# A change to a kernel

A Trainium2 kernel in Tile. Each change is traced through the code before it is run; then its result is given, and at the end why.

## The inputs

The reference program's inputs, by name, type and shape:

~~~text
L0_attn_x: float32 [8, 1024, 256]
L0_attn_W_kv_down: float32 [256, 128]
L0_attn_W_k_up: float32 [128, 256]
L0_attn_W_v_up: float32 [128, 256]
L0_attn_W_q: float32 [256, 256]
L0_attn_W_q_rope: float32 [256, 32]
L0_attn_W_k_rope: float32 [128, 32]
L0_attn_W_o: float32 [256, 256]
L0_ffn_wqkv: float32 [2, 256, 1536]
L0_ffn_q_scale: float32 [2, 64]
L0_ffn_k_scale: float32 [2, 64]
L0_ffn_wo: float32 [2, 512, 256]
L0_ffn_ln_g: float32 [2, 256]
L0_ffn_ln_b: float32 [2, 256]
L0_ffn_w1: float32 [2, 256, 1364]
L0_ffn_b1: float32 [2, 1364]
L0_ffn_w2: float32 [2, 682, 256]
L0_ffn_b2: float32 [2, 256]
~~~

## The kernel

This version passes the check below. Parts that the changes do not touch are left out, as marked.

~~~python
import itertools
import math
from contextlib import ExitStack
import numpy as np
import concourse.bass as bass
import concourse.tile as tile
from concourse import mybir
from concourse._compat import with_exitstack
from concourse.masks import make_identity
F32 = mybir.dt.float32
F32R = mybir.dt.float32r
AF = mybir.ActivationFunctionType
ALU = mybir.AluOpType
AX = mybir.AxisListType
PSUM = bass.MemoryType.PSUM
P = 128
D = 256
T = 1024
NT = T // P
EPS = 1e-5
# ... lines 21 to 26 stand in the diff
SCALE = 1.0 / math.sqrt(HD + DR)
QS = -SCALE
LOW, HIGH = 1e-30, 1e10
TURN = 1e17
DEPTH, HEADS, DH, WINDOW = 2, 8, 64, 128
INNER = HEADS * DH
HID = int(D * 4 * 2 / 3)
HCH = [(i, min(P, HID - i)) for i in range(0, HID, P)]
NHC = len(HCH)
CH = 512
NCH = T // CH
class Evacuate:
    def __init__(self, nc, pattern):
        self.nc, self.pattern, self.n = nc, pattern, 0
    def __call__(self, out, in_):
# ... lines 42 to 45 left out
        else:
            self.nc.scalar.copy(out, in_)
# ... lines 48 to 75 left out
):
    nc = tc.nc
    B = x.shape[0]
    const = ctx.enter_context(tc.tile_pool(name="const", bufs=1))
    dram = ctx.enter_context(tc.tile_pool(name="dram", bufs=1, space=bass.MemoryType.DRAM))
    ident = const.tile([P, P], F32, name="ident")
    make_identity(nc, ident)
    half = const.tile([P, 16], F32, name="half")
    nc.gpsimd.memset(half, -0.5)
    x2d = [dram.tile([P, NT, D], F32, tag=f"x2d{b}", name=f"x2d{b}") for b in range(B)]
# ... lines 86 to 89 left out
    def norm_some(xt, n, dst, off, wide, tag, small, psum, evac, b):
# ... lines 91 to 99 left out
        for g in range(n // 4):
            xn = wide.tile([P, 4, D], F32, tag=tag, name=f"xn{b}_{g}")
            for i in range(4):
                t = 4 * g + i
                nc.vector.tensor_scalar(
                    xn[:, i, :], xt[:, t, :], mv[:, t, 0:1], rstd[:, t : t + 1], ALU.subtract, ALU.mult
                )
            for c in range(2):
                ps = psum.tile([P, 512], F32, tag="mm", name=f"psn{b}_{g}_{c}")
                for i in range(4):
                    nc.tensor.transpose(ps[:, i * P : (i + 1) * P], xn[:, i, c * P : (c + 1) * P], ident)
                evac(dst[:, c, off + g * 512 : off + (g + 1) * 512], ps)
    def mla(ctx: ExitStack, verdict):
        wp = ctx.enter_context(tc.tile_pool(name="w_mla", bufs=1))
        p1 = ctx.enter_context(tc.tile_pool(name="p1", bufs=1))
# ... lines 115 to 117 left out
        late = ctx.enter_context(tc.tile_pool(name="late", bufs=1))
        small = ctx.enter_context(tc.tile_pool(name="small1", bufs=2))
        pscore = ctx.enter_context(tc.tile_pool(name="pscore", bufs=2, space=PSUM))
        pacc = ctx.enter_context(tc.tile_pool(name="pacc", bufs=1, space=PSUM))
        banks = ExitStack()
        psum = banks.enter_context(tc.tile_pool(name="psum1", bufs=2, space=PSUM))
        ctx.callback(banks.close)
        shared = None
        def two_banks(name):
            pool = pscore if shared is None else next(shared)
            return pool.tile([P, 2, 512], F32, tag="sc", name=name)
        def bank(name):
            if shared is None:
                return psum.tile([P, 512], F32, tag="mm", name=name)
            return two_banks(name)[:, 0, :]
        of = (even, odd)
        on_v, on_a = Evacuate(nc, "v"), Evacuate(nc, "a")
        HALF = [slice(n * 512, (n + 1) * 512) for n in range(2)]
# ... lines 136 to 143 left out
        QUARTER = [slice(32 * n, 32 * n + 32) for n in range(4)]
        def times(out, w, rhs, start, stop):
            for four in QUARTER:
                nc.tensor.matmul(out[four], w[:, four], rhs, start=start, stop=stop)
        def flip(out, t):
            nc.tensor.transpose(out, t, ident)
        first = load_x(0)
        wkvd = wp.tile([P, 2, P], F32, name="wkvd")
        nc.scalar.dma_start(wkvd, W_kv_down.rearrange("(c p) d -> p c d", p=P))
        wqrope = wp.tile([P, 2, DR], F32, name="wqrope")
        wkrope = wp.tile([P, DR], F32, name="wkrope")
        nc.scalar.dma_start(wqrope, W_q_rope.rearrange("(c p) d -> p c d", p=P))
        nc.scalar.dma_start(wkrope, W_k_rope)
        tab = wp.tile([P, 2, T], F32, name="tab")
        nc.scalar.dma_start(tab, rope_tab)
        wqnat = wp.tile([P, 2, D], F32, name="wqnat")
        nc.sync.dma_start(wqnat, W_q.rearrange("(c p) d -> p c d", p=P))
        wknat = wp.tile([P, D], F32, name="wknat")
        nc.sync.dma_start(wknat, W_k_up)
        wv = wp.tile([P, D], F32, name="wv")
        nc.sync.dma_start(wv, W_v_up)
        wout = late.tile([P, 2, D], F32, name="wout")
        for e in range(2):
            for r in range(4):
                lo = 32 * r + HD * e
                nc.sync.dma_start(
                    wout[lo : lo + HD],
                    W_o.rearrange("(m e r p) d -> e r p m d", m=2, e=2, r=4)[e, r],
                )
        wqr = wp.tile([P, 2, P], F32, name="wqr")
        wkr = wp.tile([P, 1, P], F32, name="wkr")
        HR = DR // 2
        for dst, src, plain in ((wqr, wqrope, (1, 1, 0, 0)), (wkr, wkrope.unsqueeze(1), (1, 0, 1, 0))):
            for n, same in enumerate(plain):
# ... lines 178 to 192 stand in the diff
        class Batch:
            def __init__(self, b):
                self.b = b
                self.sums, self.q, self.k = {}, {}, {}
            def load(self):
                self.x = load_x(self.b) if self.b else first
            def statistics(self, n, part):
                b = self.b
# ... lines 201 to 219 left out
                self.found.append((shift, rstd))
            def normalise(self, n, part):
                shift, rstd = self.found[n]
                if part == 0:
                    if n == 0:
                        self.xn = []
                    self.xn.append(p1.tile([P, 4, D], F32, tag="xn", name=f"xn{self.b}_{n}", bufs=2))
# ... lines 227 to 232 left out
            def turn(self, n, c):
# ... lines 234 to 236 left out
                ps = bank(f"psn{self.b}_{n}_{c}")
                for i in range(4):
                    flip(ps[:, i * P : (i + 1) * P], self.xn[n][:, i, c * P : (c + 1) * P])
                on_a(self.xnT[:, c, HALF[n]], ps)
            def dense(self, name, ws, rhs, n, c, part):
                first, end = c == 0 and not part, c == len(ws) - 1 and part != 0
                if first:
                    self.sums[name, n] = bank(f"{name}{self.b}_{n}")
                ps = self.sums[name, n]
                cols = slice(0, 512) if part is None else slice(256 * part, 256 * part + 256)
                times(ps[:, cols], ws[c], rhs[c][:, HALF[n]][:, cols], first, end)
                return self.sums.pop((name, n)) if end else None
            def down(self, n, c, part=None):
# ... lines 250 to 252 left out
                if ps is not None:
                    on_a(self.ckvT[:, HALF[n]], ps)
            def rope_q(self, n, c, part=None):
                if n == c == 0 and not part:
                    self.rq = p1.tile([P, T], F32, tag="rq", name=f"rq{self.b}")
                ps = self.dense("psrq", [wqr[:, 0, :], wqr[:, 1, :]], self.xnc, n, c, part)
                if ps is not None:
                    nc.vector.tensor_tensor(self.rq[:, HALF[n]], ps, tab[:, 0, HALF[n]], ALU.mult)
            def rope_k(self, n, part=None):
                if n == 0 and not part:
                    self.rk = p1.tile([P, T], F32, tag="rk", name=f"rk{self.b}")
                ps = self.dense("psrk", [wkr[:, 0, :]], [self.ckvT], n, 0, part)
                if ps is not None:
                    nc.vector.tensor_tensor(self.rk[:, HALF[n]], ps, tab[:, 1, HALF[n]], ALU.mult)
            def halves(self, ps, then, *args):
                t = p1.tile([P, 2, 512], F32R, tag="halves", name=f"halves{self.b}_{then.__name__}{args}", bufs=2)
                on_a(t[:, 0], ps)
# ... lines 270 to 277 stand in the diff
                ps = self.dense(f"psq{m}_", w, self.xnc, n, c, part)
                if ps is None:
                    return
                self.halves(ps, self.place_q, m, n)
            def place_q(self, t, m, n):
                for g in (2 * m, 2 * m + 1):
                    q = of[g % 2].tile([P, 2, 512], F32, tag=f"q{g}{n}", name=f"q{self.b}_{g}_{n}")
                    for s in range(2):
                        nc.sync.dma_start(q[s : P : 2], t[64 * (g % 2) : 64 * (g % 2) + 64])
                    self.q[g, n] = q.bitcast(F32R)
            def keys(self, m, n, part=None):
                ps = self.dense(f"psk{m}_", [wknat[:, m * P : (m + 1) * P]], [self.ckvT], n, 0, part)
                if ps is None:
# ... lines 291 to 300 left out
            def value(self, g, part=None):
                self.v = vs[self.b % 2]
                if not part:
                    self.sums["psv"] = bank(f"psv{self.b}_{g}")
                ps = self.sums["psv"]
                for i in range(2) if part is None else (part,):
                    t = 2 * g + i
                    times(ps[:, i * D : (i + 1) * D], self.ckvT[:, t * P : (t + 1) * P], wv, True, True)
                if part == 0:
                    return
                on_a(
                    self.v[:, 2 * g : 2 * g + 2, : NH * VW].rearrange("p a (h d) -> p a h d", h=NH)[..., :HD],
                    ps.rearrange("p (a h d) -> p a h d", a=2, h=NH),
                )
# ... lines 315 to 326 stand in the diff
                times(ps[:, :w], self.rk[:, kb * P : (kb + 1) * P], self.rq[:, q0 : q0 + w], True, True)
                nc.scalar.activation(er, ps[:, :w], AF.Exp, scale=SCALE)
                if q0 == kb * P:
                    nc.gpsimd.affine_select(
                        out=er[:, :P], in_=er[:, :P], pattern=[[1, P]],
                        compare_op=ALU.is_ge, fill=0.0, base=0, channel_multiplier=-1,
                    )
            def squares(self, n):
                t = (self.rq, self.rk)[n]
# ... lines 336 to 338 left out
            def reach(self):
                ps = bank(f"reach{self.b}")
                for i, four in enumerate(QUARTER):
                    nc.tensor.matmul(ps[four], ones, self.sq[i // 2][:, HALF[i % 2]], start=True, stop=True)
                nc.vector.tensor_reduce(norms[:, self.b : self.b + 1], ps, AX.X, ALU.max)
            def start(self):
                b = self.b
                self.rs = small.tile([P, 2, 4, 16], F32, tag="rs", name=f"rs{b}")
                self.acc, self.onat, self.oTs, self.adds = {}, {}, {}, {}
            def scores(self, key, parts):
# ... lines 349 to 355 stand in the diff
                        for n in range(4):
# ... lines 357 to 363 stand in the diff
                for i, sc in enumerate(two):
                    pt = late.tile([P, 2, 512], F32, tag="pt", name=f"pt{self.b}_{key}_{i}", bufs=6)
                    nc.scalar.activation(pt, sc, AF.Exp, scale=SCALE)
                    pts.append(pt)
                return pts
# ... lines 369 to 376 stand in the diff
                    t = pt.rearrange("p j (s w) -> p (j s) w", w=w)
                    nc.vector.tensor_tensor(t, t, er.to_broadcast([P, 1024 // w, w]), ALU.mult)
            def values(self, parts, pts):
                lo, ended = 0, []
                for c, g, kb in parts:
                    q0, w, _ = self.block(c, kb)
                    if kb == 0:
                        self.acc[g] = pacc.tile([P, 512], F32, tag=f"acc{g % 2}", name=f"acc{self.b}_{c}_{g}")
                    for n in range(4):
                        h = 4 * g + n
                        nc.tensor.matmul(
                            self.acc[g][32 * n : 32 * n + 32, q0 - c * 512 :],
                            self.v[:, kb, h * VW : h * VW + 32], pts[n // 2][:, n % 2, lo : lo + w],
                            start=(kb == 0), stop=(kb == 4 * c + 3),
# ... lines 391 to 399 stand in the diff
                nc.vector.transpose(nat.rearrange("p b d -> p (b d)"), oT)
                r = self.rs[:, c, g]
                nc.vector.reciprocal(r, nat[:, :, HD])
                e = g % 2
                if e == 0:
                    self.onat[c, g // 2] = nat
                nc.vector.tensor_tensor(
                    self.onat[c, g // 2][:, :, HD * e : HD * e + HD], nat[:, :, :HD],
                    r.unsqueeze(2).to_broadcast([P, 16, HD]), ALU.mult,
                )
            def turn_back(self, c, g):
                if g % 2:
                    t = late.tile([P, 512], F32, tag="oT", name=f"oT{self.b}_{c}_{g}", bufs=3)
                    nc.vector.transpose(t, self.onat.pop((c, g // 2)).rearrange("p b d -> p (b d)"))
# ... lines 414 to 416 left out
            def out_add(self, t, i, c=None):
                if i == 0 and not c:
                    self.adds[t] = bank(f"psx{self.b}_{t}").rearrange("p (i d) -> p i d", i=2)
                ps = self.adds[t]
                for n in range(2) if c is None else (c,):
                    col = (t + i) % 4 * P
                    times(ps[:, i], self.oTs[t // 4, n][:, col : col + P], wout[:, n, :], n == 0, n == 1)
                if i == 1 and c != 0:
                    del self.adds[t]
                    two = slice(t, t + 2)
                    nc.vector.tensor_tensor(self.x[:, two, :], ps, self.x[:, two, :], ALU.add)
                    nc.sync.dma_start(x2d[self.b][:, two], self.x[:, two, :])
        beside = {}
        def at(step, who, name, *args):
            beside.setdefault(step, []).append((who, name, args))
        for step, who, *what in (
            (0, -1, "out_add", 6, 1, 1), (0, 0, "query", 1, 1, 0),
            (1, 0, "query", 1, 1, 1),
            (2, 0, "low"), (2, 0, "value", 2),
            (3, 0, "keys", 1, 0), (3, 1, "statistics", 1, 1),
# ... lines 437 to 466 stand in the diff
            (34, 1, "rotary", 1, 5), (34, 2, "statistics", 1, 0),
            (35, 0, "out_add", 6, 0), (35, 0, "out_add", 6, 1, 0),
        ):
            at(step, who, *what)
        batches = [Batch(b) for b in range(B)]
        def do(b, step, low=False):
            for who, name, args in beside.get(step, []):
                if (name == "low") == low and 0 <= b + who < B:
                    act = getattr(batches[b + who], name)
                    if b == B - 1 and who == 0 and name.startswith("out"):
                        held.append((act, args))
                    else:
                        act(*args)
        units = []
        for c in (1, 0):
            for g in (0, 2):
                k0 = 4 * c
                units += [[(c, i, kb)] for kb in range(k0 + 1) for i in (g, g + 1)]
                units.append([(c, g, k0 + 2), (c, g + 1, k0 + 2)])
                units += [[(c, i, k0 + 1), (c, i, k0 + 3)] for i in (g, g + 1)]
        held = []
        for b in (-2, -1):
            for step in range(len(units)):
                do(b, step, low=True)
                do(b, step)
        ALONE = 1 + max(step for step, what in beside.items() for who, name, _ in what if who == 0 and not name.startswith("out"))
        E = mybir.EngineType
# ... lines 494 to 500 stand in the diff
                        shared = itertools.cycle((pscore, pscore, third))
                    if b < B:
# ... lines 503 to 512 stand in the diff
                    ended = []
                    if len(line) > 2 or b == B and line:
                        bt, unit, pts = line.pop(0)
                        ended = [(bt, e) for e in bt.values(unit, pts)]
                    if b == B and step == 0:
                        for act, args in held[2:]:
                            act(*args)
                    do(b, step)
# ... lines 521 to 530 stand in the diff
        verdict.add(ok, "turn")
    ST = CH // P
    NF = HID // P
    FULL = NF * P
    REST = HID - FULL
    def local(ctx: ExitStack, verdict):
        wa = ctx.enter_context(tc.tile_pool(name="w_att", bufs=1))
        small = ctx.enter_context(tc.tile_pool(name="small3", bufs=4))
        px = ctx.enter_context(tc.tile_pool(name="l_x", bufs=3))
        pxT = ctx.enter_context(tc.tile_pool(name="l_xT", bufs=2))
        p1 = ctx.enter_context(tc.tile_pool(name="l1", bufs=1))
        p2 = ctx.enter_context(tc.tile_pool(name="l2", bufs=2))
        QUARTER = [slice(32 * n, 32 * n + 32) for n in range(4)]
        def times(out, w, rhs, start, stop):
            for four in QUARTER:
                nc.tensor.matmul(out[four], w[:, four], rhs, start=start, stop=stop)
        ppair = [ctx.enter_context(tc.tile_pool(name="pair0", bufs=1, space=PSUM))]
        psum = ctx.enter_context(tc.tile_pool(name="psum3", bufs=3, space=PSUM))
        ppair.append(ctx.enter_context(tc.tile_pool(name="pair1", bufs=1, space=PSUM)))
        pacc = ctx.enter_context(tc.tile_pool(name="pacc3", bufs=1, space=PSUM))
# ... lines 551 to 555 left out
        for lo in (0, 64):
            nc.gpsimd.memset(rest_hid[lo + 32 : lo + 64], 1.0)
        stats = p1.tile([P, 2, B * DEPTH * NT], F32, name="stats")
        xs = [dram.tile([P, NT, D], F32, tag=f"xs{b}", name=f"xs{b}") for b in range(B)]
# ... lines 560 to 563 left out
        def load_attention(l):
# ... lines 565 to 568 left out
            for name, src in (("cos", xpos_cos), ("sin", xpos_sin)):
# ... lines 570 to 572 left out
                for i, sc_ in enumerate((q_scale, k_scale)):
# ... lines 574 to 594 left out
        def load_mlp(l):
# ... lines 596 to 616 left out
            for lo in (0, 64):
                nc.sync.dma_start(w["2"][lo : lo + REST, NF, :], w2[l, FULL:])
                nc.sync.dma_start(w["2"][lo + REST : lo + REST + 1, NF, :], b2[l].rearrange("(o e) -> o e", o=1))
# ... lines 620 to 636 left out
        def statistics(t, key):
# ... lines 638 to 647 left out
        def normalise(t, found):
            mv, rstd = found
            for i in range(ST):
                nc.vector.tensor_scalar(
                    t[:, i, :], t[:, i, :], mv[:, i, 0:1], rstd[:, i : i + 1], ALU.subtract, ALU.mult
                )
        def squares(t, key, z):
# ... lines 655 to 663 left out
        def turn(dst, off, t, key, chunks=range(2)):
            for c in chunks:
                ps = psum.tile([P, CH], F32, tag="mm", name=f"pst{key}_{c}")
                for i in range(ST):
                    nc.tensor.transpose(ps[:, i * P : (i + 1) * P], t[:, i, c * P : (c + 1) * P], ident)
                evac(dst[:, c, off : off + CH], ps)
        def stream(b, l):
# ... lines 671 to 675 left out
            if l == 0:
                found = [statistics(xs_[:, parts[0]], f"s{b}_0")]
            yield
            if l == 0:
                normalise(xs_[:, parts[0]], found[0])
                found.append(statistics(xs_[:, parts[1]], f"s{b}_1"))
# ... lines 682 to 684 left out
            for n in range(NCH):
                if l == 0 and n == ((l, b) == (0, 0)):
                    normalise(xs_[:, parts[1]], found[1])
                if (l, b) == (0, 0):
                    for c in range(2):
                        turn(xT, 1 + n * CH, xs_[:, parts[n]], f"s{b}_{l}_{n}", chunks=(c,))
# ... lines 691 to 694 left out
                squares(xs_[:, parts[n]], f"s{b}_{l}_{n}", z)
                for i in range(ST):
                    for c in range(2):
                        lo = 1 + n * CH + i * P
                        nc.sync.dma_start(
                            xT[:, c, lo : lo + P].rearrange("p (a t) -> p a t", t=32),
# ... lines 701 to 703 left out
        PLACES = 4
# ... lines 705 to 708 left out
        pairs = [pool.tile([P, 4, 2 * P], F32, name=f"pair{i}") for i, pool in enumerate(ppair)]
# ... lines 710 to 712 left out
        class Pass:
            def __init__(self, n, l, b, w, x_, xT):
                self.n, self.l, self.b, self.w, self.x_, self.xT = n, l, b, w, x_, xT
                self.y = ys[n % 3]
                self.hs, self.rot, self.vs, self.pts, self.oTs, self.done = {}, {}, {}, {}, {}, {}
# ... lines 718 to 721 left out
            def qk(self, i):
# ... lines 723 to 725 left out
                for n in range(2):
                    for c in range(2):
                        times(
# ... lines 729 to 736 left out
                for lo, hi in ((0, H), (H, 0)):
                    nc.vector.tensor_tensor(
                        t2[:, :, :, lo : lo + H], qk[:, :, :, hi : hi + H],
                        S[:, i, :, lo : lo + H].unsqueeze(2).to_broadcast([P, 2, HEADS, H]), ALU.mult,
# ... lines 741 to 749 left out
            def v(self, i):
                key = self.key(i)
                pv = psum.tile([P, INNER], F32, tag="mm", name=f"pv{key}")
                for c in range(2):
                    times(pv, self.left(i)[c], self.w["qkv"][:, c, 2 * INNER :], c == 0, c == 1)
                self.vs[i] = p1.tile([P, INNER], F32, tag="v", name=f"v{key}", bufs=6)
                evac(self.vs[i], pv)
            def transposes(self, i):
                key = self.key(i)
                r = self.rot.pop(i).rearrange("p n h d -> p n (h d)").rearrange("p n (c x d) -> p n x c d", c=4, x=4)
# ... lines 760 to 776 left out
            def scores(self, i):
                n = 2 if i + 1 < NT else 1
                at = i % PLACES
                q = qkT.rearrange("p i a n c t -> p (i a) n c t")[:, 4 * at : 4 * at + 4 * n]
                self.pts[i] = []
                for g in range(2):
                    key = f"{self.key(i)}_{g}"
                    flat = next(turns)
                    for c in range(2):
                        for j in range(2):
                            rows = slice(64 * j, 64 * j + DH)
                            for t in range(4):
                                keys = slice(32 * t, 32 * t + 32)
                                q0, q1 = 32 * t, min(32 * t + 32 + P, n * P)
                                nc.tensor.matmul(
                                    flat[keys, 2 * j + c, q0:q1].rearrange("p (b t) -> p b t", t=32),
                                    qkT[rows, at, t, 1, 2 * g + c, :],
                                    q[rows, q0 // 32 : q1 // 32, 0, 2 * g + c, :], start=True, stop=True,
# ... lines 795 to 806 left out
                    self.pts[i].append(pt)
# ... lines 808 to 814 left out
            def values(self, i):
                key, vs, pts = self.key(i), self.vs, self.pts
                blocks = [(i - 1, P)] if i else []
                blocks.append((i, 0))
                o = pacc.tile([P, 2, 2, P], F32, tag="acc", name=f"o{key}")
# ... lines 820 to 837 left out
                self.done[i] = o, s
            def divide(self, i):
                key, vs, pts, oTs = self.key(i), self.vs, self.pts, self.oTs
                o, s = self.done.pop(i)
                rs = p1.tile([P, 2, P], F32, tag="lrs", name=f"rs{key}")
                nc.vector.reciprocal(rs, s)
                if i % 2 == 0:
                    oTs[i // 2] = p2.tile([P, 4, 2 * P], F32, tag="oT", name=f"oT{key}")
                at = self.n * NT + i
                nc.vector.tensor_reduce(stats[:, 1, at : at + 1], s, AX.XY, ALU.add)
# ... lines 848 to 851 left out
                nc.vector.tensor_reduce(stats[:, 0, at : at + 1], rs, AX.XY, ALU.add)
                if i:
                    del vs[i - 1], pts[i - 1]
            def output(self, n):
                oT = self.oTs.pop(n)
                x_, y, key = self.x_, self.y, f"{self.b}_{self.l}"
                two = slice(2 * n, 2 * n + 2)
                ps = psum.tile([P, 2, D], F32, tag="mm", name=f"psw{key}_{n}")
                for i in range(2):
                    for c in range(4):
                        times(ps[:, i, :], oT[:, c, i * P : (i + 1) * P], self.w["o"][:, c, :], c == 0, c == 3)
                nc.vector.tensor_tensor(x_[:, two], ps, x_[:, two], ALU.add)
                rows = slice(2 * n * P, (2 * n + 2) * P)
                nc.sync.dma_start(y[rows, :P].rearrange("(t p) d -> p t d", p=P), x_[:, two, :P])
                rows = slice(2 * n * P + 1, (2 * n + 2) * P + 1)
                nc.sync.dma_start(y[rows, P:].rearrange("(t p) d -> p t d", p=P), x_[:, two, P:])
                m, o = divmod(2 * n + 2, ST)
                if o == 0:
                    self.hs[m - 1] = p2.tile([P, ST, D], F32, tag="h", name=f"h{key}_{m - 1}")
                    rows = slice((m - 1) * CH, m * CH)
                    nc.sync.dma_start(self.hs[m - 1], y[rows].rearrange("(t p) d -> p t d", p=P))
        passes = [(l, b) for l in range(DEPTH) for b in range(B)]
# ... lines 874 to 877 left out
        def look_at_chunk(k):
            if k < len(chunks):
                n, m = chunks[k]
                found[k] = statistics(made[n].hs[m], f"h{made[n].key(m)}")
        def norm_chunk(k):
            if k < len(chunks):
                n, m = chunks[k]
                normalise(made[n].hs[m], found.pop(k))
        ON_PE = (0, len(chunks) - 1)
        def turn_chunk(k):
            if k < len(chunks) and k not in ON_PE:
                n, m = chunks[k]
                z = zhs[k % 2]
                squares(made[n].hs.pop(m), f"h{made[n].key(m)}", z)
                ds[k] = p2.tile([P, 4 * ST, 2, 32], F32, tag="d", name=f"d{made[n].key(m)}")
                nc.sync.dma_start(ds[k].rearrange("p b c t -> p (b c t)"), z.rearrange("p a f -> p (a f)"))
        def scale_chunk(k, w):
            if k in ON_PE:
                n, m = chunks[k]
                d = p2.tile([P, 2, CH], F32, tag="d", name=f"d{made[n].key(m)}")
                t = made[n].hs.pop(m)
                for c in range(2):
                    ps = psum.tile([P, CH], F32, tag="mm", name=f"psth{k}_{c}")
                    for i in range(ST):
                        nc.tensor.transpose(ps[:, i * P : (i + 1) * P], t[:, i, c * P : (c + 1) * P], ident)
# ... lines 903 to 913 left out
        def mlp():
# ... lines 915 to 922 left out
            for k, (q, n) in enumerate(chunks):
                l, b, x_ = made[q].l, made[q].b, made[q].x_
                key = made[q].key(n)
                d = ds.pop(k)
                def up(i):
                    ps = psum.tile([P, CH], F32, tag="mm", name=f"ag{key}_{i}")
                    for c in range(2):
                        times(
# ... lines 931 to 963 left out
                for g, ps in enumerate(sums):
                    for t in range(2):
                        cols = slice((2 * g + t) * P, (2 * g + t + 1) * P)
                        for i in range(NF):
                            times(ps[:, t, :], hid[:, i, cols], w["2"][:, i, :], t == i == 0, False)
                def rest(w=w, sums=sums, l=l, b=b, n=n, x_=x_, xt=xt):
                    for t in range(2):
                        for g, ps in enumerate(sums):
                            rows = slice(64 * g, 64 * g + 64)
                            times(
                                ps[:, t, :], rest_hid[rows, t * P : (t + 1) * P], w["2"][rows, NF, :], False, t == 1
                            )
                    for g, ps in enumerate(sums):
# ... lines 977 to 980 left out
                        else:
                            rows = slice(n * CH + 2 * g * P, n * CH + (2 * g + 2) * P)
                            both = xt[:, 2 * g : 2 * g + 2]
                            nc.vector.tensor_tensor(both, x_[:, part], both, ALU.add)
                            nc.sync.dma_start(out[b, rows].rearrange("(t p) d -> p t d", p=P), both)
                rests.append(rest)
# ... lines 987 to 1002 left out
        for _ in range(3 + 2 * NCH):
# ... lines 1004 to 1006 left out
        units = mlp()
        next(units)
# ... lines 1009 to 1017 left out
        with tc.manual_schedule(engines={E.PE, E.DVE, E.Activation, E.Pool}):
            for step in range(windows + LAG):
                n, i = divmod(step, NT)
                if step < windows and i == 0:
# ... lines 1022 to 1026 left out
                    made[n] = Pass(n, l, b, w, *ready.pop(n))
                late = step < windows and n and i == 0 and b == 0
                each(step, "both", 4)
                if not late:
                    each(step, "qk", 0)
                each(step, "transposes", 1)
                if not late:
                    each(step, "v", 0)
                while held:
                    j = held.pop()
                    made[j // NT].output(j % NT // 2)
                if step >= LAG:
                    next(units, None)
# ... lines 1040 to 1046 left out
                while rests:
                    rests.pop()()
                each(step, "divide", 4)
                j = step - 6
                if 0 <= j < windows and j % 2 == 0:
                    if full and step + 1 < windows:
                        held.append(j)
                    else:
                        made[j // NT].output(j % NT // 2)
                elif 0 <= j < windows - 1 and (j + 1) % (B * NT) == 0:
                    w["o"] = load_o(passes[(j + 1) // NT][0])
                if step >= LAG - 2:
                    next(units, None)
                if late:
# ... lines 1061 to 1067 left out
                while rests:
                    rests.pop()()
# ... lines 1070 to 1076 left out
    def general_mla(ctx: ExitStack):
        wp = ctx.enter_context(tc.tile_pool(name="w_mla", bufs=1))
        xp = ctx.enter_context(tc.tile_pool(name="x_mla", bufs=2))
        p1 = ctx.enter_context(tc.tile_pool(name="p1", bufs=1))
        p2 = ctx.enter_context(tc.tile_pool(name="p2", bufs=2))
        small = ctx.enter_context(tc.tile_pool(name="small1", bufs=4))
        psum = ctx.enter_context(tc.tile_pool(name="psum1", bufs=3, space=PSUM))
# ... lines 1084 to 1104 left out
        with nc.allow_non_contiguous_dma(reason="weights, once"):
            for c in range(2):
                rows = slice(c * P, (c + 1) * P)
# ... lines 1108 to 1153 left out
        for b in range(B):
# ... lines 1155 to 1163 left out
            rq = p2.tile([P, T], F32, tag="rq", name=f"rq{b}")
            rope(rq, [wqa[:, 0, :], wqa[:, 1, :]], [wqb[:, 0, :], wqb[:, 1, :]],
                 [xnT[:, 0, :], xnT[:, 1, :]], QS, f"q{b}_")
            rk = p2.tile([P, T], F32, tag="rk", name=f"rk{b}")
# ... lines 1168 to 1179 left out
            for pr in range(NPAIR):
# ... lines 1181 to 1193 left out
                acc = psum.tile([P, NT, 2, HD], F32, tag="acc", name=f"acc{b}_{pr}", bufs=1)
                sums = small.tile([P, NT, 2], F32, tag="sums", name=f"sums{b}_{pr}")
                for qt in range(NT):
                    nk = (qt + 1) * P
                    scs = []
                    for j in range(2):
                        rows = slice(64 * j, 64 * j + KD)
# ... lines 1201 to 1207 left out
                    for j, sc in enumerate(scs):
# ... lines 1209 to 1211 left out
                        low = small.tile([P, 1], F32, tag="low", name=f"low{key}")
# ... lines 1213 to 1241 left out
            for t in range(NT):
# ... lines 1243 to 1245 left out
                oT = p2.tile([P, 2, P], F32, tag="oT", name=f"oT{b}_{t}")
# ... lines 1247 to 1302 left out
    def general_local(ctx: ExitStack):
        p1 = ctx.enter_context(tc.tile_pool(name="f1", bufs=1))
        p2 = ctx.enter_context(tc.tile_pool(name="f2", bufs=2))
        p3 = ctx.enter_context(tc.tile_pool(name="f3", bufs=3))
        small = ctx.enter_context(tc.tile_pool(name="small2", bufs=4))
        psum = ctx.enter_context(tc.tile_pool(name="psum2", bufs=3, space=PSUM))
# ... lines 1309 to 1331 left out
        def window(l, b, w, xT, before):
# ... lines 1333 to 1382 left out
            acc = psum.tile([P, HEADS, DH], F32, tag="acc", name=f"acc{key}", bufs=1)
            sums = small.tile([P, HEADS], F32, tag="wsums", name=f"sums{key}")
            for g in range(2):
                sc = psum.tile([P, 4, 2, WINDOW], F32, tag="big", name=f"sc{key}_{g}", bufs=2)
                pt = p2.tile([P, 4, 2, WINDOW], F32, tag="p", name=f"p{key}_{g}")
                for i in range(4):
                    h = 4 * g + i
                    rows = slice(64 * (h % 2), 64 * (h % 2) + DH)
# ... lines 1391 to 1394 left out
                    low = small.tile([P, 1], F32, tag="wlow", name=f"low{key}_{h}")
# ... lines 1396 to 1422 left out
        def attention(l, b, xT):
            xA = stream(f"xA{b}_{l}")
            kv = None
            for n in range(NCH):
                oT = p1.tile([P, 4, CH], F32, tag="oT", name=f"oT{b}_{l}_{n}")
# ... lines 1428 to 1553 left out
    with tc.tile_pool(name="psum_v", bufs=1, space=PSUM) as psum:
        ps = psum.tile([1, 1], F32, name="psbad")
        nc.tensor.matmul(ps, bad, column, start=True, stop=True)
        nc.vector.tensor_copy(count, ps)
    taken = nc.values_load(count[0:1, 0:1], min_val=0, max_val=P)
    with tc.If(taken > 0):
        with ExitStack() as one:
            general_mla(one)
        with ExitStack() as weights:
# ... lines 1563 to 1565 left out
            with tc.tile_pool(name="rawtables", bufs=1) as tmp:
# ... lines 1567 to 1600 left out
def _build(inputs):
# ... lines 1602 to 1604 left out
    for name, a in [(n, inputs[n]) for n in _INS] + list(_tables().items()):
        a = np.ascontiguousarray(a)
        arrays[f"in_{name}_dram"] = a
        args.append(
            nc.dram_tensor(f"in_{name}_dram", a.shape, mybir.dt.from_np(a.dtype), kind="ExternalInput").ap()
        )
    shape = arrays["in_L0_attn_x_dram"].shape
    args.append(nc.dram_tensor("out_0_dram", shape, F32, kind="ExternalOutput").ap())
# ... lines 1613 to 1620 left out
~~~

## The check

Each version is built for the chip and then run in the instruction-level simulator with its race detector on. The run must end, and the outputs must be finite and agree with the reference within bounds. A version can fail by a data race, a semaphore race, a deadlock, NaN or inf, wrong values, a read of memory that it has not written, or a refusal by the build. The simulator fills memory that was never written with NaN and refuses most reads of bytes that still belong to an earlier tile. Tile gives a tile its slot at its first write; tiles of one tag take their slots in the order in which the code first writes them, while other ready work may be reordered; a deadlock over slots is found when the kernel is built.

## Change 1, to the kernel above

~~~diff
--- before.py
+++ after.py
@@ -21,6 +21,7 @@
 MASKED = 1e30
 TOP = 3e38
 NH, HD, DR = 16, 16, 32
+INSIDE = (0, 3)
 NPAIR = NH // 2
 KD = HD + DR
 VW = HD + 1
@@ -178,15 +179,21 @@
                 for a in range(2):
                     lo = (a if same else 1 - a) * HR
                     nc.scalar.copy(dst[:, :, n * DR + a * HR : n * DR + a * HR + HR], src[:, :, lo : lo + HR])
-        minus = wp.tile([P, P], F32R, name="minus")
-        nc.scalar.mul(minus, ident, -1.0)
         vs = []
         for i in range(2):
             t = of[i].tile([P, NT, NH * VW + 32 - VW], F32, name=f"v{i}")
             nc.gpsimd.memset(t[:, :, : NH * VW].rearrange("p t (h d) -> p t h d", d=VW)[..., HD:], 1.0)
             nc.gpsimd.memset(t[:, :, NH * VW :], 1.0)
             vs.append(t)
-        ers = [late.tile([P, 1280 + 2048 * c], F32, name=f"er{c}") for c in range(2)]
+        ers = [late.tile([P, 1280 + (2048 - 512 * len(INSIDE)) * c], F32, name=f"er{c}") for c in range(2)]
+        fold = [wp.tile([P, P], F32, name=f"fold{i}") for i in range(2)]
+        for i, rows in enumerate(((0, 64), (0, 32))):
+            nc.gpsimd.memset(fold[i], 0.0)
+            for lo in rows:
+                for four in QUARTER:
+                    nc.scalar.copy(fold[i][lo : lo + 32, four], ident[lo : lo + 32, lo : lo + 32])
+        rqx = late.tile([P, 512], F32, name="rqx")
+        rkx = late.tile([P, 2, P], F32, name="rkx")
         norms = wp.tile([P, B], F32, name="norms")
         ones = wp.tile([P, 32], F32, name="ones_m")
         nc.gpsimd.memset(ones, 1.0)
@@ -270,8 +277,7 @@
                 self.pending = ps, t, then, args
             def low(self):
                 ps, t, then, args = self.pending
-                nc.tensor.matmul(ps, minus, t[:, 0], start=False, stop=True, skip_group_check=True)
-                on_a(t[:, 1], ps)
+                nc.vector.tensor_tensor(t[:, 1], ps, t[:, 0], ALU.subtract)
                 then(t.bitcast(F32), *args)
             def query(self, m, n, c, part=None):
                 w = [wqnat[:, i, m * P : (m + 1) * P] for i in range(2)]
@@ -315,12 +321,25 @@
             def block(self, c, kb):
                 q0 = max(c * 512, kb * P)
                 w = (c + 1) * 512 - q0
+                if c == 1 and kb in INSIDE:
+                    return q0, w, None
                 at = 0
-                for i in list(range(4 * c + 1)) + [4 * c + 1, 4 * c + 3, 4 * c + 2]:
+                for i in [4 * c + 1, 4 * c + 3, 4 * c + 2] + list(range(4 * c + 1)):
                     if i == kb:
                         break
-                    at += (c + 1) * 512 - max(c * 512, i * P)
+                    if c == 0 or i not in INSIDE:
+                        at += (c + 1) * 512 - max(c * 512, i * P)
                 return q0, w, ers[c][:, at : at + w]
+            def explicit(self, i):
+                t, out = (self.rq[:, HALF[1]], rqx) if i == 0 else (self.rk, rkx)
+                ps = bank(f"fold{i}_{self.b}")
+                if i == 0:
+                    times(ps, fold[0], t, True, True)
+                    on_a(out, ps)
+                    return
+                for j, kb in enumerate(INSIDE):
+                    times(ps[:, j * P : (j + 1) * P], fold[1], t[:, kb * P : (kb + 1) * P], True, True)
+                on_a(out.rearrange("p a k -> p (a k)"), ps[:, : 2 * P])
             def rotary(self, c, kb):
                 q0, w, er = self.block(c, kb)
                 ps = bank(f"psR{self.b}_{c}_{kb}")
@@ -349,7 +368,7 @@
                 two = [two_banks(f"sc{self.b}_{key}_{i}") for i in range(2)]
                 lo = 0
                 for c, g, kb in parts:
-                    q0, w, _ = self.block(c, kb)
+                    q0, w, er = self.block(c, kb)
                     k = self.k[g, kb // 4][:, kb % 4 * P : (kb % 4 + 1) * P]
                     q = self.q[g, c][:, :, q0 - c * 512 :]
                     for h in (1, 0):
@@ -357,7 +376,13 @@
                             rows = slice(32 * n, 32 * n + 32)
                             nc.tensor.matmul(
                                 two[n // 2][:, n % 2, lo : lo + w], k[rows], q[rows, h],
-                                start=(h == 1), stop=(h == 0),
+                                start=(h == 1), stop=(h == 0 and er is not None),
+                            )
+                    if er is None:
+                        for n, rows in enumerate(QUARTER):
+                            nc.tensor.matmul(
+                                two[n // 2][:, n % 2], rkx[rows, INSIDE.index(kb), :], rqx[rows],
+                                start=False, stop=True,
                             )
                     lo += w
                 pts = []
@@ -369,8 +394,10 @@
             def turned(self, parts, pts):
                 c, g, kb = parts[0]
                 _, w, er = self.block(c, kb)
+                if er is None:
+                    return
                 if len(parts) == 2 and parts[1][1] == g:
-                    er = ers[c][:, sum(512 for i in range(4 * c + 1)) :][:, :512]
+                    er = ers[c][:, :512]
                     w = 512
                 er = er.unsqueeze(1)
                 for pt in pts:
@@ -391,9 +418,7 @@
                         )
                     lo += w
                     if kb == 4 * c + 3:
-                        oT = late.tile([P, 512], F32, tag="oaT", name=f"oaT{self.b}_{c}_{g}", bufs=2)
-                        on_a(oT, self.acc.pop(g))
-                        ended.append((c, g, oT))
+                        ended.append((c, g, self.acc.pop(g)))
                 return ended
             def finished(self, c, g, oT):
                 nat = late.tile([P, 16, 32], F32, tag="onat", name=f"onat{self.b}_{c}_{g}", bufs=2)
@@ -437,30 +462,30 @@
             (4, 0, "low"), (4, 0, "keys", 1, 1), (4, 1, "normalise", 0, 0),
             (5, 0, "low"), (5, 0, "query", 0, 0, 0), (5, 1, "normalise", 0, 1),
             (6, 0, "query", 0, 0, 1), (6, 1, "normalise", 1, 0),
-            (7, 0, "low"), (7, -1, "out_add", 0, 0), (7, -1, "out_add", 0, 1),
-            (8, -1, "out_add", 2, 0), (8, -1, "out_add", 2, 1),
-            (9, 0, "value", 3),
+            (7, 0, "low"), (7, 0, "value", 3),
+            (8, -1, "out_add", 0, 0), (8, -1, "out_add", 0, 1),
+            (9, -1, "out_add", 2, 0), (9, -1, "out_add", 2, 1),
             (10, 0, "query", 1, 0, 0), (10, 1, "normalise", 1, 1),
             (11, 0, "query", 1, 0, 1), (11, 1, "turn", 0, 0),
-            (12, 0, "low"), (12, 0, "rotary", 0, 0), (12, 1, "turn", 0, 1),
-            (13, 0, "rotary", 0, 2), (13, 1, "down", 0, 0),
-            (14, 0, "rotary", 0, 3), (14, 1, "down", 0, 1),
-            (15, 0, "rotary", 0, 1), (15, 1, "turn", 1, 0),
-            (16, 1, "down", 1, 0), (16, 1, "turn", 1, 1),
-            (17, 1, "down", 1, 1), (17, 1, "rope_q", 0, 0, 0),
-            (18, 1, "rope_q", 0, 0, 1), (18, 1, "rope_q", 0, 1),
-            (19, 1, "rope_q", 1, 0), (19, 1, "rope_k", 0, 0),
-            (20, 1, "rope_k", 0, 1), (20, 1, "rope_q", 1, 1), (20, 2, "load"),
-            (21, 1, "rope_k", 1), (21, 1, "query", 0, 1, 0, 0),
-            (22, 1, "query", 0, 1, 0, 1), (22, 1, "query", 0, 1, 1), (22, 1, "squares", 0),
-            (23, 1, "low"), (23, 1, "keys", 0, 0), (23, 2, "statistics", 0, 0), (23, 1, "squares", 1),
-            (24, 1, "low"), (24, 1, "value", 0),
-            (25, 1, "value", 1),
-            (26, 1, "keys", 0, 1), (26, 2, "statistics", 0, 1),
-            (27, 1, "low"), (27, 1, "rotary", 1, 0),
-            (28, 1, "rotary", 1, 1),
+            (12, 0, "low"), (12, 0, "rotary", 0, 0),
+            (13, 0, "rotary", 0, 2), (13, 1, "turn", 0, 1),
+            (14, 0, "rotary", 0, 3), (14, 1, "down", 0, 0),
+            (15, 0, "rotary", 0, 1), (15, 1, "down", 0, 1),
+            (16, 1, "turn", 1, 0), (16, 1, "turn", 1, 1),
+            (17, 1, "down", 1, 0), (17, 1, "rope_q", 0, 0, 0),
+            (18, 1, "down", 1, 1), (18, 1, "rope_q", 0, 0, 1),
+            (19, 1, "rope_q", 0, 1),
+            (20, 1, "rope_q", 1, 0), (20, 2, "load"),
+            (21, 1, "rope_k", 0), (21, 1, "rope_q", 1, 1),
+            (22, 1, "rope_k", 1), (22, 1, "query", 0, 1, 0), (22, 1, "squares", 0),
+            (23, 1, "query", 0, 1, 1), (23, 2, "statistics", 0, 0),
+            (24, 1, "low"), (24, 1, "keys", 0, 0), (24, 1, "squares", 1),
+            (25, 1, "low"), (25, 1, "value", 0),
+            (26, 1, "value", 1), (26, 2, "statistics", 0, 1),
+            (27, 1, "keys", 0, 1),
+            (28, 1, "low"), (28, 1, "rotary", 1, 1),
             (29, 1, "rotary", 1, 2), (29, 1, "rotary", 1, 7),
-            (30, 1, "rotary", 1, 3),
+            (30, 1, "explicit", 0), (30, 1, "explicit", 1),
             (31, 1, "rotary", 1, 6), (31, 0, "out_add", 4, 0),
             (32, 0, "out_add", 4, 1), (32, 1, "reach"),
             (33, 1, "rotary", 1, 4),
@@ -494,7 +519,7 @@
         line, done, turning = [], [], []
         with tc.manual_schedule(engines={E.PE, E.DVE, E.Activation, E.Pool}):
             for b in range(B + 1):
-                for step in range(len(units) if b < B else 9):
+                for step in range(len(units) if b < B else 10):
                     if b == B - 1 and step == ALONE:
                         banks.close()
                         third = banks.enter_context(tc.tile_pool(name="pscore2", bufs=1, space=PSUM))
@@ -503,10 +528,14 @@
                         if step == 0:
                             batches[b].start()
                         line.append((batches[b], units[step], batches[b].scores(step, units[step])))
-                    do(b, step, low=True)
+                    if done:
+                        bt, (c, g, oT) = done.pop(0)
+                        bt.finished(c, g, oT)
+                        turning.append((bt, (c, g)))
                     if len(line) > 1 or b == B:
                         for bt, unit, pts in line[-2 : -1] if b < B else line[-1:] if step == 0 else []:
                             bt.turned(unit, pts)
+                    do(b, step, low=True)
                     if b == B and step == 0:
                         for act, args in held[:2]:
                             act(*args)
@@ -521,10 +550,6 @@
                     if turning:
                         bt, e = turning.pop(0)
                         bt.turn_back(*e)
-                    if done:
-                        bt, e = done.pop(0)
-                        bt.finished(*e)
-                        turning.append((bt, e[:2]))
                     done += ended
         ok = small.tile([P, B], F32, tag="okr", name="okr", bufs=1)
         nc.vector.tensor_scalar(ok, norms, math.log(TURN) / SCALE, None, ALU.is_le)
~~~

### Trace

1. Hunks in order.
- `INSIDE = (0, 3)`: key blocks taken out of the table `ers[1]`.
- Setup: `minus` goes. `ers[1]` shrinks. `fold0`, `fold1` (wp) and `rqx`, `rkx` (late) are new.
- `low`: a PE matmul and an ACT copy become one DVE subtract.
- `block`: new order and gaps. `explicit` is new and takes one PSUM bank per call.
- `scores`: stop flag moved, plus four matmuls for INSIDE blocks.
- `turned`: returns on `er is None`; the pair slice is now `[:512]`.
- `values`: `oaT` is gone and the PSUM accumulator itself is handed on.
- Schedule table: steps 7 to 30 reshuffled.
- Main loop: tail of 10 steps; `finished` moves to the top; `low` follows `turned`.

2. Does `block` stay inside `ers`? Widths for c=1 are 512 for kb 0 to 4, then 384, 256, 128. Size is 1280 + 2048 - 1024 = 2304. Offsets: kb5 at 0, kb7 at 384, kb6 at 512, kb1 at 768, kb2 at 1280, kb4 at 1792, ending at 2304. For c=0: kb1 at 0, kb3 at 384, kb2 at 512, kb0 at 768, ending at 1280. Both fit exactly. The pair (k0+1, k0+3) takes 384 + 128 = 512 columns from 0, which is `ers[c][:, :512]`.

3. Is every table slice still written? The c=1 rotaries run for kb 1 (28), 2 and 7 (29), 6 (31), 4 (33), 5 (34). The c=0 rotaries run at 12 to 15. Blocks 0 and 3 are never read, because `turned` returns first. There are 13 units per c=1 pair of groups and 5 per c=0 pair, so 36 steps, with c=1 in 0 to 25. The last c=1 `turned` is at 26, before the rewrite at 28. The c=0 reads end in the next step 0, before 12.

4. Is the folded rotation the right sum? `fold[0]` has identity blocks at rows 0 and 64 for every column quarter, so `rqx[32n+j] = rq[j] + rq[64+j]`. `fold[1]` gives `rk[j] + rk[32+j]`. The weights are plain for q in quarters (1,1,0,0) and for k in (1,0,1,0). The old dot product over 128 rows expands (plain + swapped)q times (plain + swapped)k, and the picked rows are one plain and one swapped each. The contents of `rope_tab` are not shown, but this layout is what the four-term product needs. `exp(SCALE*(a+r))` replaces `exp(SCALE*a)*exp(SCALE*r)`, with the same positive sign. Blocks 0 and 3 lie below query 512, so no diagonal mask is lost.

5. Are the fold operands initialised and legal? Pool memsets all of each fold tile, then ACT copies 32x32 blocks from the written `ident` at equal partitions. Tile orders those writes. The names differ, in the same form as the simultaneously live `er0` and `er1`. `explicit` 0 writes all of `rqx`; `explicit` 1 writes two 128-column blocks, exactly the 256 columns of `rkx`.

6. Are `rqx` and `rkx` ready and not overwritten early? For b+1 they are written at step 30. `rope_q` 1,1 ends at 21 and `rope_k` 1 at 22. Batch b reads them for kb 0 and 3 at steps 0, 1, 6, 7, 13, 14, 19, 20. Batch 0 gets them in the prelude b=-1. Nothing is missing.

7. Accumulation: INSIDE units have a single part, lo=0 and w=512. For head n, h=1 starts, h=0 leaves the group open, and the F32 matmul adds with `start=False, stop=True` on the same 512 columns. Could row tiles meet in a bank? `two[n // 2][:, n % 2]` gives each n its own 2 KiB bank, and the rows match `rkx[rows]`, `rqx[rows]` at the same partition. The Trainium skill (PSUM) says a later matmul without `first_mm` adds where the bit is set; the h=1 matmul sets it and no other group opens in that bank. Each matmul has matching operand dtypes, F32R pair or F32 pair. The group is closed before the Exp reads it.

8. `low` on DVE: `ps` is PSUM F32 and `t[:, 0]` is SBUF, so there is only one PSUM tensor input. The output F32R tile is in SBUF. `ps - hi` equals the old `ps + (-1)*hi`. ACT's earlier read and this one share a bank, and Tile serialises them. No visible use of `minus` remains.

9. Accumulator passed raw: is `pacc` (bufs=1) freed in time? Take group g ending with unit s. Its `values` run at s+2, and g+1's at s+3. `finished(g)` is at the top of s+3 and `finished(g+1)` at the top of s+4. The next `acc0` write is in `values` at s+4 and `acc1` at s+5, both later in code order. No slot cycle arises. All 128 partitions and 512 columns are written at kb=0 (four 32-row slices, q0 - c*512 = 0), so the transpose reads nothing stale. DVE may read PSUM at fp32; output `nat` is SBUF. The Trainium skill does not forbid a PSUM source for the 32x32 transpose, nor confirm it, so some build risk stays.

10. `turn_back` now follows `finished` in the same step. For g odd, `onat[c, g//2]` was filled at the previous step and just now. `onat` bufs=2: the even tile lives until this `turn_back`, the odd one only within `finished`, so a slot is free. Results for c=1 exist at 28, needed at 31; for c=0 at next step 2, needed at 8.

11. PSUM `mm` has two banks and PE order is fixed, so could three be open? Steps 10 to 12: query open, turn beside it, then `low`. Step 14: down open; step 15: rotary beside it, then down closes. Step 17: down and `rope_q` open, two; step 18 closes down, 19 closes `rope_q`. Step 20: `rope_q` 1 open; 21: `rope_k` opens and closes, then `rope_q` closes. Step 22: `rope_k` closes, query opens; 23 leaves it pending; 24 `low`, then keys; 25 `low`, then value. Step 27 keys, 28 `low`, then rotary. Step 30 has two closed uses. Never three, and no second pending overwrites `self.pending`.

12. Part arguments: `query(0,1,0)` then `(0,1,1)` with part None gives first at c=0 and end at c=1 over 512 columns. `rope_k(0)` with None allocates `rk` and ends at once. `squares` at 22 and 24 follow both halves. `value(3)` at 7 precedes use of kb 6 in `values` at step 12. `down` of b+1 starts at 14, after the last `ckvT` reader at 7. The bodies of `squares` and `down` are partly left out.

13. Tail: at b == B, two units remain in `line`. Step 1 yields g=3; step 2 finishes and turns it; out_adds run at 8 and 9, covered by `range` 10. ALONE is still 1 + 15 = 16, with no `mm` bank open there. SBUF: 4 KiB of `oaT` and 4 KiB of `ers` go, 3 KiB plus 1 KiB arrive, so no space risk.

14. Weighing: no fault was met. The riskiest new accesses are the DVE transpose straight from the accumulator, closed for ordering by `bt.finished(c, g, oT)` standing before `bt.values`, and the INSIDE matmuls, closed by `stop=(h == 0 and er is not None)`. What remains is a build rule on the transpose's PSUM source and the unseen table layout. The forecast is a pass.

Verdict before the run: it passes the check (chance of passing: 84 in 100).

### Result

The version passed the check.

## Why change 1 passed

A near version produced NaN or inf:

~~~text
NonfiniteError: x2d7_74 has 65536 nan elements, 50%
~~~

From that version to this one:

~~~diff
--- before.py
+++ after.py
@@ -520,5 +520,5 @@
         with tc.manual_schedule(engines={E.PE, E.DVE, E.Activation, E.Pool}):
             for b in range(B + 1):
-                for step in range(len(units) if b < B else 9):
+                for step in range(len(units) if b < B else 10):
                     if b == B - 1 and step == ALONE:
                         banks.close()
~~~

The weak place is the last batch's drain. The change moves `(9, -1, "out_add", 2, 0), (9, -1, "out_add", 2, 1)` one step later than the old step 8. Entries with `who` of -1 serve batch B-1 only while `b == B`, and only for the steps that loop walks. `for step in range(len(units) if b < B else 10)` walks 0 to 9, so both calls run.

In the near version `else 9` ends at step 8. `do(b, step)` never reaches key 9, so tiles 2 and 3 of the last batch are never written by `nc.sync.dma_start(x2d[self.b][:, two], self.x[:, two, :])`. The message fits: two tiles are 128 * 2 * 256 = 65536 elements, half of a four-tile access of 131072, and the name begins with `x2d7`, likely batch 7, the last. The two versions differ only in this bound. The deciding rule comes from the code: a table entry beyond the drain's range is silently skipped. The NaN is the simulator's filling of unwritten memory, by the check's own text. On a chip the missing stores would leave those rows of `x2d` without their result (not run).

The trace in hindsight. The forecast was right. Step 13 decided it: it placed the last batch's `out_add` calls "at 8 and 9, covered by `range` 10", which is the exact line the near version lacks. Step 14 ranked the transpose and the INSIDE matmuls as riskiest and did not mention the loop bound. Recounted: 2304 and 1280 table columns, 36 units, `ALONE` of 16, two open banks at most. The pass settles, for this checker, the doubts about a PSUM source for `nc.vector.transpose` and about the `rope_tab` layout in step 4; for the chip it settles neither. Step 7's F32R pairing and step 12's `squares` and `down` rested on left-out lines.

To carry over. When a change moves entries of a step table later, check that the shortened final loop that drains the last batch still reaches the highest step used with `who` of -1, and count the stores lost if it does not.
